# A change to a kernel

A Trainium2 kernel in Tile. Each change is traced through the code before it is run; then its result is given, and at the end why.

## The inputs

From the reference program:

~~~python
kernel_name = 'mk_decoder_postln_d2_seqx_r4_b2f78e'
~~~

The reference program's inputs, by name, type and shape:

~~~text
x: float32 [4, 1024, 256]
ctx_1024: float32 [4, 154, 256]
mask_BxS2_bk0: bool [4, 154]
L0_attn_w_in: float32 [768, 256]
L0_attn_b_in: float32 [768]
L0_attn_w_out: float32 [256, 256]
L0_attn_b_out: float32 [256]
L0_xattn_Wq: float32 [1024, 256]
L0_xattn_bq: float32 [1024]
L0_xattn_Wk: float32 [1024, 256]
L0_xattn_bk: float32 [1024]
L0_xattn_Wv: float32 [1024, 256]
L0_xattn_bv: float32 [1024]
L0_xattn_Wo: float32 [256, 1024]
L0_xattn_bo: float32 [256]
L0_ffn_w1: float32 [1024, 256]
L0_ffn_conv_w: float32 [1024, 1, 3]
L0_ffn_conv_b: float32 [1024]
L0_ffn_w2: float32 [256, 1024]
L1_attn_W_query: float32 [256, 256]
L1_attn_W_key: float32 [256, 256]
L1_attn_W_value: float32 [256, 256]
L1_xattn_Wq: float32 [256, 256]
L1_xattn_bq: float32 [256]
L1_xattn_Wkv: float32 [256, 512]
L1_xattn_bkv: float32 [512]
L1_xattn_Wo: float32 [256, 256]
L1_xattn_bo: float32 [256]
L1_ffn_W_r: float32 [256, 256]
L1_ffn_W_k: float32 [256, 256]
L1_ffn_W_v: float32 [256, 256]
L1_ffn_mu_r: float32 [256]
L1_ffn_mu_k: float32 [256]
~~~

## The kernel

This version passes the check below. Parts that the changes do not touch are left out, as marked.

~~~python
from contextlib import ExitStack
import concourse.bass as bass
import concourse.tile as tile
from concourse import mybir
from concourse.masks import make_causal_mask, make_identity
from concourse._compat import with_exitstack
F32 = mybir.dt.float32
BF16 = mybir.dt.bfloat16
U8 = mybir.dt.uint8
AF = mybir.ActivationFunctionType
ALU = mybir.AluOpType
AX = mybir.AxisListType
PSUM = bass.MemoryType.PSUM
P = 128
NB = 4
S = 1024
E = 256
LK = 154
NC = S // P
# ... lines 20 to 24 left out
def decoder_kernel(ctx: ExitStack, tc: tile.TileContext, a: dict, out: bass.AP):
    nc = tc.nc
    ctx.enter_context(nc.allow_non_contiguous_dma(reason="small strided parameter loads"))
    const = ctx.enter_context(tc.tile_pool(name="const", bufs=1))
    xpool = ctx.enter_context(tc.tile_pool(name="x", bufs=1))
# ... lines 30 to 32 left out
    xwpool = second_weights.enter_context(tc.tile_pool(name="xw", bufs=1))
# ... lines 34 to 46 left out
        return load(src.partition_broadcast(P), [P, src.shape[0]], tag, pool=pool)
    xs = []
# ... lines 49 to 53 left out
    for b in range(NB):
        xs.append(xpool.tile([P, NC, E], F32, tag=f"x{b}", name=f"x{b}"))
# ... lines 56 to 66 left out
    l0x_bq = load(a["L0_xattn_bq"], [P, 8], "xbq", pool=xwpool)
    l0x_bk = load(a["L0_xattn_bk"], [P, 8], "xbk", pool=xwpool)
    l0x_bv = load(a["L0_xattn_bv"], [P, 8], "xbv", pool=xwpool)
    l0x_bo = load_bcast("L0_xattn_bo", "xbo", xwpool)
    ident = const.tile([P, P], F32, tag="ident", name="ident")
# ... lines 72 to 82 left out
    ctxT = const.tile([P, NB, 2, LK], F32, tag="ctxT", name="ctxT")
    for b in range(NB):
        nc.scalar.dma_start(
            out=ctxT[:, b, :, :], in_=a["ctxT"][b].rearrange("(e p) k -> p e k", p=P)
        )
    def layernorm(b, dst=None, c0=0, n=NC, scalar=False):
        xb = xs[b][:, c0 : c0 + n, :]
        st = small.tile([P, NC, nc.vector.BN_STATS_DIM], F32, tag="bnst", name="bnst", bufs=2)
        mv = small.tile([P, NC, nc.vector.BN_AGGR_DIM], F32, tag="bnmv", name="bnmv", bufs=2)
        for c in range(n):
            nc.vector.bn_stats(st[:, c, :], xb[:, c, :])
            nc.vector.bn_aggr(mv[:, c, :], st[:, c, :])
        ve = small.tile([P, NC], F32, tag="ve", name="ve", bufs=2)
        nc.vector.tensor_scalar(ve[:, :n], mv[:, :n, 1], EPS, None, ALU.add)
        rstd = small.tile([P, NC], F32, tag="rstd", name="rstd", bufs=2)
        nc.gpsimd.tensor_tensor(rstd[:, :n], ve[:, :n], neghalf[:, :n], ALU.pow)
        o = xb if dst is None else dst
        if scalar:
            nmr = small.tile([P, NC], F32, tag="nmr", name="nmr", bufs=2)
            nc.vector.scalar_tensor_tensor(nmr[:, :n], mv[:, :n, 0], -1.0, rstd[:, :n], ALU.mult, ALU.mult)
        for c in range(n):
            if scalar:
                nc.scalar.activation(
                    o[:, c, :], xb[:, c, :], AF.Identity, bias=nmr[:, c : c + 1], scale=rstd[:, c : c + 1]
                )
            else:
                nc.vector.tensor_scalar(
                    o[:, c, :], xb[:, c, :], mv[:, c, 0:1], rstd[:, c : c + 1], ALU.subtract, ALU.mult
                )
    def self_attention(wk, pss, psa):
        def pe(ins):
            tc.keep_in_program_order(ins)
        def mm(o, l, r, start, stop):
            pe(nc.tensor.matmul(o, l, r, start=start, stop=stop))
        def bank():
            return pss.tile([P, 512], F32, tag="s", name="s")
        bq4 = wk.tile([P, 2], F32, tag="bq4", name="bq4", bufs=1)
        nc.vector.tensor_scalar(bq4, l0a_bq, 0.25, None, ALU.mult)
# ... lines 121 to 124 left out
        nc.vector.tensor_reduce(
            row16, ident.rearrange("p (g r) -> p g r", g=4)[:, :, 16], AX.X, ALU.add
        )
        kpads, qpads = [], []
        for i in range(3):
            kp = wk.tile([P, S], F32, tag=f"kp{i}", name=f"kp{i}", bufs=1)
            nc.vector.memset(kp, 0.0)
            nc.vector.tensor_scalar(kp, kp, row16, None, ALU.add)
# ... lines 133 to 137 left out
        vts, nmps, nmts = [], [], []
        for i in range(2):
            vt = wk.tile([P, NC, H, 32], F32, tag=f"v{i}", name=f"v{i}", bufs=1)
            nc.gpsimd.memset(vt, 0.0)
            nc.gpsimd.memset(vt[:, :, :, 16:17], 1.0)
            vts.append(vt)
            nmp = wk.tile([P, 4, NC, 3], F32, tag=f"nmp{i}", name=f"nmp{i}", bufs=1)
            nc.gpsimd.memset(nmp, -3.0e38)
            nmps.append(nmp)
            nmt = wk.tile([P, NC, 4, 32], F32, tag=f"nmt{i}", name=f"nmt{i}", bufs=1)
            nc.gpsimd.memset(nmt, 0.0)
            nmts.append(nmt)
        bo2 = wk.tile([P, E], F32, tag="bo2", name="bo2", bufs=1)
        t = bank()
        for e in range(2):
            bvb = wk.tile([P, P], F32, tag="bvb", name="bvb", bufs=1)
            nc.vector.tensor_scalar(bvb, ones, l0a_bv[:, e : e + 1], None, ALU.mult)
            mm(t[:, :E], bvb, l0a_wo[:, e, :], e == 0, e == 1)
        nc.vector.tensor_tensor(bo2, t[:, :E], l0a_bo, ALU.add)
        events = []
        def at(when, f, *args):
            events.append((when, len(events), f, args))
        xTs, ons, sts, qss, pts, accs, ots = {}, {}, {}, {}, {}, {}, {}
        def x_transposed(b, e, q):
            if (e, q) == (0, 0):
                xTs[b] = wk.tile([P, 2, S], F32, tag="xT", name="xT", bufs=1)
            t = bank()
            for j in range(4):
                pe(nc.tensor.transpose(
                    t[:, j * P : (j + 1) * P], xs[b][:, 4 * q + j, e * P : (e + 1) * P], ident
                ))
            (nc.vector.tensor_copy, nc.scalar.copy)[e](xTs[b][:, e, q * 512 : (q + 1) * 512], t)
        def later_x(b):
            pe(load_x(b))
        def values(b, i):
            t = bank()
            for j in range(2):
                c = 2 * i + j
                for e in range(2):
                    mm(
                        t[:, j * E : (j + 1) * E],
                        xTs[b][:, e, c * P : (c + 1) * P],
                        l0a_w[:, e, 2 * E :],
                        e == 0,
                        e == 1,
                    )
            (nc.vector.tensor_copy, nc.scalar.copy)[i % 2](
                vts[b % 2][:, 2 * i : 2 * i + 2, :, 0:16],
                t.rearrange("p (c h d) -> p c h d", c=2, h=H),
            )
        def projected(kind, i, q):
# ... lines 189 to 192 left out
            t = bank()
            for e in range(2):
                mm(
                    t,
                    l0a_w[:, e, w0 + h * P : w0 + (h + 1) * P],
                    xTs[b][:, e, q * 512 : (q + 1) * 512],
# ... lines 199 to 220 left out
        def a_unit(s, u, pair):
            t = [bank() for _ in range(2)]
            qt, kt, nmp = qpads[s % 2], kpads[s % 3], nmps[s % 2]
            rows = [slice(64 * pair + 32 * g, 64 * pair + 32 * g + 32) for g in range(2)]
            rounds = []
            if u < 7:
                for qc, k0, n, c0 in a_units[u]:
                    rounds.append([
                        (
                            t[g][:, c0 : c0 + n], qt[rows[g], qc * P : (qc + 1) * P],
                            kt[rows[g], k0 : k0 + n], True, True,
# ... lines 232 to 234 left out
                def after():
                    for g in range(2):
                        for qc, k0, n, c0 in a_units[u]:
                            i = 2 if k0 else 1
                            nc.vector.tensor_reduce(
                                nmp[:, 2 * pair + g, qc, i : i + 1], t[g][:, c0 : c0 + n], AX.X, ALU.max
                            )
            else:
                q0 = 4 * (u - 7)
                for j in range(4):
                    cols = slice((q0 + j) * P, (q0 + j + 1) * P)
                    rounds.append([
                        (t[g][:, j * P : (j + 1) * P], qt[rows[g], cols], kt[rows[g], cols], j == 0, False)
# ... lines 248 to 258 left out
        def shifted_queries(s):
# ... lines 260 to 264 left out
            for q in range(2):
                t = bank()
                for j in range(4):
                    pe(nc.tensor.transpose(
                        t[:, j * P : (j + 1) * P], nmt[:, 4 * q + j, :, :].rearrange("p g r -> p (g r)"), ident
                    ))
                cols = slice(q * 512, (q + 1) * 512)
                nc.vector.tensor_tensor(qs[:, cols], t, qpads[s % 2][:, cols], ALU.add)
# ... lines 273 to 275 left out
        def width(qh, kc):
            return 512 - P * max(0, kc - 4 * qh)
        def b_unit(s, i, pair):
            qh, pieces = b_sets[i]
            t = [bank() for _ in range(2)]
            kt, qt = kpads[s % 3], qss[s]
            rows = [slice(64 * pair + 32 * g, 64 * pair + 32 * g + 32) for g in range(2)]
            total = sum(width(qh, kc) for kc, _ in pieces)
            rounds = []
            for kc, c0 in pieces:
                n = width(qh, kc)
                rounds.append([
                    (
                        t[g][:, c0 : c0 + n], kt[rows[g], kc * P : (kc + 1) * P],
                        qt[rows[g], (qh + 1) * 512 - n : (qh + 1) * 512], True, True,
# ... lines 291 to 293 left out
            def after():
# ... lines 295 to 297 left out
                for c0 in [c0 for kc, c0 in pieces if kc >= 4 * qh]:
                    v = p[:, :, c0 : c0 + P]
# ... lines 300 to 303 left out
                pts[s, i, pair] = p
            return rounds, after
        def together(*units):
            made = [f(*args) for f, *args in units]
            for r in range(max(len(rounds) for rounds, _ in made)):
                for rounds, _ in made:
# ... lines 310 to 312 left out
            for _, after in reversed(made):
                after()
        def weighted(s, i):
            b, t4 = divmod(s, 4)
            qh, pieces = b_sets[i]
            first, last = i in (0, 3), i in (2, 9)
            if first:
                accs[s, qh] = psa.tile([P, 512], F32, tag="o", name="acc")
            acc = accs[s, qh]
            p2 = [pts.pop((s, i, pair)) for pair in range(2)]
            for kc, c0 in pieces:
                n = width(qh, kc)
                for g in range(4):
                    mm(
                        acc[32 * g : 32 * g + 32, 512 - n : 512],
                        vts[b % 2][:, kc, 4 * t4 + g, :],
                        p2[g // 2][:, g % 2, c0 : c0 + n],
                        first,
                        last,
                    )
            if last:
                if qh == 0:
                    ots[s] = wk.tile([P, S], F32, tag="ot", name="ot")
                nc.scalar.copy(ots[s][:, qh * 512 : (qh + 1) * 512], acc)
        def normalised(s, i):
            b, t4 = divmod(s, 4)
            if t4 == 0 and i == 0:
                ons[b] = wk.tile([P, NC, E], F32, tag="on", name="on", bufs=1)
            ot = ots[s]
            c0 = 4 * i
            on = ons[b][:, :, t4 * 64 : (t4 + 1) * 64].rearrange("p c (g d) -> p c g d", g=4)
            t = bank()
            for j in range(4):
                c = c0 + j
                pe(nc.tensor.transpose(t[:, j * P : (j + 1) * P], ot[:, c * P : (c + 1) * P], ident))
# ... lines 348 to 350 left out
            nc.vector.tensor_tensor(
                on[:, c0 : c0 + 4],
                v[:, :, :, 0:16],
                rs.unsqueeze(3).to_broadcast([P, 4, 4, 16]),
                ALU.mult,
            )
        def turned_back(b, e, q):
            if (e, q) == (0, 0):
                ots[b, "n"] = wk.tile([P, 2, S], F32, tag="onT", name="onT", bufs=1)
            t = bank()
            for j in range(4):
                pe(nc.tensor.transpose(
                    t[:, j * P : (j + 1) * P], ons[b][:, 4 * q + j, e * P : (e + 1) * P], ident
                ))
            nc.scalar.copy(ots[b, "n"][:, e, q * 512 : (q + 1) * 512], t)
        def out_projected(b, i):
            onT = ots[b, "n"]
            t = bank()
# ... lines 369 to 379 left out
            nc.vector.tensor_tensor(
                y, t.rearrange("p (c n) -> p c n", c=2), bo2.unsqueeze(1).to_broadcast([P, 2, E]), ALU.add
            )
            xb = xs[b][:, 2 * i : 2 * i + 2, :]
            nc.vector.scalar_tensor_tensor(xb, y, 0.0, xb, ALU.max, ALU.add)
            nc.vector.scalar_tensor_tensor(xb, y, 0.0, xb, ALU.min, ALU.add)
# ... lines 386 to 388 left out
        for b in range(NB):
            t0 = 4 * b * T
            for i in range(4):
                q, e = divmod(i, 2)
                if b:
                    at(t0 - 2 * T + (3.5, 7.5, 9.5, 11.5)[i], x_transposed, b, e, q)
                else:
                    at(-60 + i + q, x_transposed, b, e, q)
                at(t0 + (i // 2 - 1) * T + (3.5, 7.5)[i % 2], values, b, i)
                at(t0 + 5 * T + 3.5 + 4 * i, turned_back, b, e, q)
                at(t0 + (i // 2 + 7) * T + (11.5, 15.5)[i % 2] if b < 3 else t0 + 6 * T + i, out_projected, b, i)
        for i in range(2 * NB):
# ... lines 401 to 411 left out
        for s in range(4 * NB):
# ... lines 413 to 417 left out
            for i in range(10):
                at((s + 1) * T + (2 * i + 4.5 if i < 8 else 20.1 + 0.3 * (i - 8)), weighted, s, i)
        for s in range(4 * NB + 1):
            for j in range(18):
                units = []
                if s < 4 * NB:
                    units.append((a_unit, s, (7, 8, 0, 1, 2, 3, 4, 5, 6)[j // 2], 1 - j % 2))
                if s > 0:
                    units.append((b_unit, s - 1, j // 2, j % 2))
                at(s * T + 1 + j, together, *units)
            if s > 0:
                at(s * T + 19, together, *[(b_unit, s - 1, 9, pair) for pair in range(2)])
        for _, _, f, args in sorted(events, key=lambda e: e[:2]):
            f(*args)
    with (
        tc.tile_pool(name="l0a", bufs=2) as wk,
        tc.tile_pool(name="ps_l0a", bufs=7, space=PSUM) as pss,
        tc.tile_pool(name="ps_l0o", bufs=1, space=PSUM) as psa,
    ):
        self_attention(wk, pss, psa)
    first_weights.close()
    more_weights = ExitStack()
    xwpool = more_weights.enter_context(tc.tile_pool(name="xw2", bufs=1))
    l0x_wq = load_kxn("L0_xattn_wq", "xw0", xwpool)
    l0x_wv = load_kxn("L0_xattn_wv", "xw2", xwpool)
    l0x_wo = load_kxn("L0_xattn_wo", "xw3", xwpool)
    quantised = {}
    for name, c in (("L0_ffn_w1", 2), ("L0_ffn_w2", 8)):
        quantised[name] = (
# ... lines 447 to 459 stand in the diff
        for i in range(5):
            p = wk.tile([P, 4 * P + 4 * KR], F32, tag=f"p{i}", name=f"p{i}", bufs=1)
            nc.gpsimd.memset(p, 0.0)
            ps.append(p)
        for i in range(2):
            vr = wk.tile([P, 4, P], F32, tag=f"vr{i}", name=f"vr{i}", bufs=1)
            nc.gpsimd.memset(vr, 0.0)
# ... lines 467 to 478 stand in the diff
        xTs, kts, vts, qts, pts, prs, ots, rss = {}, {}, {}, {}, {}, {}, {}, {}
        def weight_quant(name):
            w = wk.tile([P, 2048], F32, tag="wf", name="wf", bufs=1)
            src = a[name].rearrange("(c p) n -> p c n", p=P)
# ... lines 483 to 489 stand in the diff
            sc = small.tile([P, 1], F32, tag="wsc", name="wsc")
            nc.vector.reciprocal(sc, mean)
# ... lines 492 to 506 stand in the diff
            if i == 0:
                kts[b] = wk.tile([P, 8, LK], F32, tag="kt", name="kt")
            t = slot()
            for j in range(4):
                t8 = 4 * i + j
                o = t[:, j // 2, (j % 2) * 256 : (j % 2) * 256 + LK]
                for e in range(2):
                    mm(o, l0x_wk[:, e, t8 * P : (t8 + 1) * P], ctxT[:, b, e, :], e == 0, e == 1)
            nc.vector.tensor_tensor(
                kts[b][:, 4 * i : 4 * i + 4, :],
                t.rearrange("p a (c n) -> p (a c) n", c=2)[:, :, :LK],
# ... lines 518 to 561 stand in the diff
            for i in range(2):
                for g in range(2):
                    rows = slice(64 * g, 64 * g + 64)
                    mm(t[:, g, i, :], qts[s][rows, i, j * P : (j + 1) * P], kts[b][rows, 2 * t4 + i, :], True, True)
            nmx = small.tile([P, 2, 2], F32, tag="nmx", name="nmx")
            ssum = small.tile([P, 2, 2], F32, tag="ssum", name="ssum")
            rs = small.tile([P, 2, 2], F32, tag="rs", name="rs")
            nc.vector.tensor_reduce(nmx.rearrange("p i g -> p g i"), t, AX.X, ALU.max, negate=True)
            u = wk.tile([P, 4, LK], F32, tag="u", name="u", bufs=3)
            for i in range(2):
                for g in range(2):
                    nc.scalar.activation(
                        u[:, 2 * i + g, :], t[:, g, i, :], AF.Exp,
                        bias=nmx[:, i, g : g + 1], accum_out=ssum[:, i, g : g + 1],
                    )
            nc.vector.reciprocal(rs, ssum)
            p = ps[(4 * s + j) % 5]
            rs = rs.rearrange("p i g -> p (i g)")
            for h in range(4):
                nc.gpsimd.tensor_scalar(
                    p[:, h * P : (h + 1) * P], u[:, h, :P], rs[:, h : h + 1], 1.0, ALU.mult, ALU.mult
                )
            nc.gpsimd.tensor_tensor(
                p[:, 4 * P :].rearrange("p (h n) -> p h n", h=4)[:, :, :LR],
                u[:, :, P:],
                rs.unsqueeze(2).to_broadcast([P, 4, LR]),
                ALU.mult,
            )
        def turned(s, j):
            if j == 0:
# ... lines 592 to 663 stand in the diff
    mid_weights = ExitStack()
    mpool = mid_weights.enter_context(tc.tile_pool(name="w3", bufs=1))
    cw = load(a["L0_ffn_conv_w"], [P, 8, 3], "cw", pool=mpool)
    cb = load(a["L0_ffn_conv_b"], [P, 8], "cb", pool=mpool)
    l1a_wqT = load_kxn("L1_attn_W_query", "aw1", mpool)
    l1a_wkT = load_kxn("L1_attn_W_key", "aw2", mpool)
    l1a_wv = load_kxn("L1_attn_W_value", "aw3", mpool)
    l1x_w = load_kxn("L1_xattn_wqkv", "qkv")
    l1x_bq = load(a["L1_xattn_bq"], [P, 4], "bq")
    l1x_bk = load(a["L1_xattn_bk"], [P, 4], "bk")
    l1x_bv = load(a["L1_xattn_bv"], [P, 2], "bv")
    l1x_wo = load_kxn("L1_xattn_wo", "wo")
    l1x_bo = load_bcast("L1_xattn_bo", "bo")
    wr = load_kxn("L1_ffn_W_r", "fw1")
    wkk = load_kxn("L1_ffn_W_k", "fw2")
    wv = load_kxn("L1_ffn_W_v", "fw3")
    mus = load(a["L1_ffn_mu"], [P, 2, 2], "mus")
    def feed_forward_and_attention(wk, pss, pst, psf):
        def pe(ins):
            tc.keep_in_program_order(ins)
        def mm(o, l, r, start, stop):
            pe(nc.tensor.matmul(o, l, r, start=start, stop=stop))
        def slot():
            return pss.tile([P, 2, 512], F32, tag="s", name="s")
        def bank():
            return pst.tile([P, 512], F32, tag="t", name="t")
# ... lines 690 to 700 left out
        def at(when, f, *args):
            events.append((when, len(events), f, args))
        scs, dqs, sc2s, dq2s, xqTs, rows, gts, ams, gqs = {}, {}, {}, {}, {}, {}, {}, {}, {}
        def act_scales(amax, wmean):
            am = small.tile([P, NC], F32, tag="am", name="am", bufs=2)
            nc.vector.tensor_scalar(am, amax, 1e-5, None, ALU.max)
            sc = small.tile([P, NC], F32, tag="sc", name="sc", bufs=4)
            nc.vector.reciprocal(sc, am)
            nc.vector.tensor_scalar(sc, sc, 127.0, None, ALU.mult)
            dq = small.tile([P, NC], F32, tag="dq", name="dq", bufs=4)
            nc.vector.tensor_scalar(dq, am, wmean, 1.0 / 127.0, ALU.mult, ALU.mult)
            return sc, dq
        def token_scales(b):
            amax = small.tile([P, NC], F32, tag="amax", name="amax", bufs=2)
            nc.vector.tensor_reduce(amax, xs[b], AX.X, ALU.max, apply_absolute_value=True)
            scs[b], dqs[b] = act_scales(amax, w1m)
        def quantised_x(b, q):
            if q == 0:
                xqTs[b] = wk.tile([P, 2, S], BF16, tag="xqT", name="xqT", bufs=1)
            ts = [fbank(BF16) for _ in range(2)]
            xr = wk.tile([P, 4, E], F32, tag="xr", name="xr", bufs=1)
            nc.vector.tensor_tensor(
                xr, xs[b][:, 4 * q : 4 * q + 4, :],
                scs[b][:, 4 * q : 4 * q + 4].unsqueeze(2).to_broadcast([P, 4, E]), ALU.mult,
            )
            xq = wk.tile([P, 4, E], BF16, tag="xq", name="xq", bufs=1)
            nc.vector.tensor_scalar(xq, xr, RND, RND, ALU.add, ALU.subtract)
# ... lines 728 to 730 left out
            for e in range(2):
                nc.scalar.copy(xqTs[b][:, e, q * 512 : (q + 1) * 512], ts[e])
        def token_rows(b, kind, tag, q):
            if q == 0:
                rows[b, tag] = wk.tile([P, S], F32, tag=tag, name=tag, bufs=1)
            t = fbank()
            vals = kind[b]
            for j in range(4):
                c = 4 * q + j
                pe(nc.tensor.transpose(
                    t[:, j * P : (j + 1) * P], vals[:, c : c + 1].to_broadcast([P, P]), ident
                ))
            nc.scalar.copy(rows[b, tag][:, q * 512 : (q + 1) * 512], t)
        def hidden(b, hc):
# ... lines 745 to 748 left out
            for q in range(2):
                t = fbank()
                cols = slice(q * 512, (q + 1) * 512)
                for e in range(2):
                    mm(t, w1q[:, e, hc * P : (hc + 1) * P], xqTs[b][:, e, cols], e == 0, e == 1)
                nc.vector.tensor_tensor(
                    ht[:, 1 + q * 512 : 1 + (q + 1) * 512], t, rows[b, "dq"][:, cols], ALU.mult
# ... lines 756 to 760 left out
            nc.vector.scalar_tensor_tensor(g, ht[:, 0:S], cw[:, hc, 0:1], g, ALU.mult, ALU.add)
            nc.vector.scalar_tensor_tensor(g, ht[:, 2 : S + 2], cw[:, hc, 2:3], g, ALU.mult, ALU.add)
# ... lines 763 to 770 left out
        def hidden_scales(b, q):
            if q == 0:
                scs[b, "a"] = small.tile([P, NC], F32, tag="amax2", name="amax2", bufs=2)
            t = fbank()
            for j in range(4):
                c = 4 * q + j
                pe(nc.tensor.transpose(t[:, j * P : (j + 1) * P], ams[b][:, c * P : (c + 1) * P], ident))
# ... lines 778 to 782 left out
        def quantised_hidden(b, hc):
# ... lines 784 to 786 left out
            nc.vector.tensor_tensor(g, g, rows[b, "sc"], ALU.mult)
            nc.vector.tensor_scalar(gqs[b][:, hc, :], g, RND, RND, ALU.add, ALU.subtract)
        def fed_forward(b, k):
# ... lines 790 to 797 left out
            for i in range(2):
                c = 2 * k + i
                xb = xs[b][:, c, :]
                nc.vector.scalar_tensor_tensor(
                    xb, t[:, i * E : (i + 1) * E], dq2s[b][:, c : c + 1], xb, ALU.mult, ALU.add
# ... lines 803 to 806 left out
        def joined_weight():
            t = slot()
# ... lines 809 to 811 left out
            nc.vector.tensor_scalar(am_w, t[:, :, :E], 0.0625, None, ALU.mult)
        xTs, qts, vts, pts, ptTs = {}, {}, {}, {}, {}
        def x_transposed(b, e):
            if e == 0:
                xTs[b] = wk.tile([P, 2, S], F32, tag="xT", name="xT", bufs=1)
            t = slot()
            for c in range(NC):
                pe(nc.tensor.transpose(
                    t[:, c // 4, (c % 4) * P : (c % 4 + 1) * P], xs[b][:, c, e * P : (e + 1) * P], ident
                ))
            nc.scalar.copy(xTs[b][:, e, :], t.rearrange("p a n -> p (a n)"))
        def queries(b, m):
            if m == 0:
                qts[b] = wk.tile([P, 2, S], F32, tag="qt", name="qt", bufs=1)
            t = slot()
            for q in range(2):
                for e in range(2):
                    mm(
                        t[:, q, :], am_w[:, e, m * P : (m + 1) * P], xTs[b][:, e, q * 512 : (q + 1) * 512],
                        e == 0, e == 1,
                    )
            nc.scalar.copy(qts[b][:, m, :], t.rearrange("p a n -> p (a n)"))
        def values(b, i):
            if i == 0:
                vts[b] = wk.tile([P, NC, E], F32, tag="v", name="v", bufs=1)
            t = slot()
            for j in range(4):
                c = 4 * i + j
                for e in range(2):
                    mm(
                        t[:, j // 2, (j % 2) * E : (j % 2 + 1) * E], xTs[b][:, e, c * P : (c + 1) * P],
                        l1a_wv[:, e, :], e == 0, e == 1,
                    )
            nc.scalar.copy(
                vts[b][:, 4 * i : 4 * i + 4, :], t.rearrange("p a (c n) -> p (a c) n", c=2)
            )
        def scores(b, c):
            t = slot()
            for q in range(2):
                for m in range(2):
                    mm(
                        t[:, q, :], xTs[b][:, m, c * P : (c + 1) * P], qts[b][:, m, q * 512 : (q + 1) * 512],
# ... lines 854 to 863 left out
            pts[b, c] = p, rs
        def turned(b, c):
            p, _ = pts[b, c]
            pt = ptTs[b, c] = wk.tile([P, NC, P], F32, tag="pt", name="pt")
            for q in range(2):
                t = bank()
                for j in range(4):
                    i = 4 * q + j
                    pe(nc.tensor.transpose(t[:, j * P : (j + 1) * P], p[:, i * P : (i + 1) * P], ident))
                nc.scalar.copy(pt[:, 4 * q : 4 * q + 4, :], t.rearrange("p (j n) -> p j n", j=4))
        def weighted(b, c):
            _, rs = pts.pop((b, c))
            pt = ptTs.pop((b, c))
            y = bank()
            for i in range(NC):
                mm(y[:, :E], pt[:, i, :], vts[b][:, i, :], i == 0, i == NC - 1)
            nc.vector.scalar_tensor_tensor(
                xs[b][:, c, :], y[:, :E], rs, xs[b][:, c, :], ALU.mult, ALU.add
            )
            if c % 4 == 3:
                layernorm(b, None, c - 3, 4, True)
        T = 100
        at(T - 5, joined_weight)
        for b in range(NB):
# ... lines 888 to 902 left out
            for e in range(2):
                at(t0 + 1.5 * e, x_transposed, b, e)
                at(t0 + 3 + 4 * e, queries, b, e)
                at(t0 + 11 + 4 * e, values, b, e)
            for c in range(NC):
                at(t0 + 19 + 9 * c, scores, b, c)
                at(t0 + 19 + 9 * c + 11, turned, b, c)
                at(t0 + 19 + 9 * c + 14, weighted, b, c)
        for _, _, f, args in sorted(events, key=lambda e: e[:2]):
            f(*args)
    with (
        tc.tile_pool(name="mid", bufs=2) as wk,
        tc.tile_pool(name="ps_ms", bufs=2, space=PSUM) as pss,
        tc.tile_pool(name="ps_mt", bufs=2, space=PSUM) as pst,
        tc.tile_pool(name="ps_mf", bufs=2, space=PSUM) as psf,
    ):
        feed_forward_and_attention(wk, pss, pst, psf)
    mid_weights.close()
    def cross_attention_and_feed_forward(wk, pss, psa):
        def pe(ins):
            tc.keep_in_program_order(ins)
        def mm(o, l, r, start, stop):
            pe(nc.tensor.matmul(o, l, r, start=start, stop=stop))
        def bank():
            return pss.tile([P, 512], F32, tag="s", name="s")
        LR = LK - P
        KR = 32
        bq4 = wk.tile([P, 4], F32, tag="bq4", name="bq4", bufs=1)
        nc.vector.tensor_scalar(bq4, l1x_bq, 0.25, None, ALU.mult)
# ... lines 932 to 934 left out
        vts, vrs, krs, nmts = [], [], [], []
        for i in range(2):
# ... lines 937 to 939 left out
            vts.append(vt)
            vr = wk.tile([P, 4, P], F32, tag=f"vr{i}", name=f"vr{i}", bufs=1)
            nc.gpsimd.memset(vr, 0.0)
            for g in range(4):
                nc.gpsimd.memset(vr[KR * g : KR * g + LR, :, KR * g + 16 : KR * g + 17], 1.0)
            vrs.append(vr)
# ... lines 946 to 948 left out
            nmt = wk.tile([P, NC, 4, 32], F32, tag=f"nmt{i}", name=f"nmt{i}", bufs=1)
            nc.gpsimd.memset(nmt, 0.0)
            nmts.append(nmt)
        bo2 = wk.tile([P, E], F32, tag="bo2", name="bo2", bufs=1)
        t = bank()
        for e in range(2):
            bvb = wk.tile([P, P], F32, tag="bvb", name="bvb", bufs=1)
            nc.vector.tensor_scalar(bvb, ones, l1x_bv[:, e : e + 1], None, ALU.mult)
            mm(t[:, :E], bvb, l1x_wo[:, e, :], e == 0, e == 1)
        nc.vector.tensor_tensor(bo2, t[:, :E], l1x_bo, ALU.add)
        events = []
        def at(when, f, *args):
            events.append((when, len(events), f, args))
        xTs, bos, mfs, ons, kts, qts, pts, ots = {}, {}, {}, {}, {}, {}, {}, {}
        def mask(b):
# ... lines 964 to 966 left out
            nc.vector.tensor_scalar(mf, m8, NEG, None, ALU.mult)
# ... lines 968 to 972 left out
            nc.vector.tensor_scalar(nan0, nan0, 0.0, None, ALU.mult)
            bos[b] = wk.tile([P, E], F32, tag="bo", name="bo")
            nc.vector.tensor_scalar(bos[b], bo2, nan0, None, ALU.add)
        def x_transposed(b, e, q):
            if (e, q) == (0, 0):
                xTs[b] = wk.tile([P, 2, S], F32, tag="xT", name="xT", bufs=1)
            t = bank()
            for j in range(4):
                pe(nc.tensor.transpose(
                    t[:, j * P : (j + 1) * P], xs[b][:, 4 * q + j, e * P : (e + 1) * P], ident
                ))
            (nc.vector.tensor_copy, nc.scalar.copy)[e](xTs[b][:, e, q * 512 : (q + 1) * 512], t)
        def keys(b, i):
# ... lines 986 to 988 left out
            t = bank()
            for j in range(2):
                t4 = 2 * i + j
                o = t[:, j * 256 : j * 256 + LK]
                w0 = 512 + t4 * P
                for e in range(2):
                    mm(o, l1x_w[:, e, w0 : w0 + P], ctxT[:, b, e, :], e == 0, False)
                mm(o, sel, mfs[b], False, True)
            tiles = slice(2 * i, 2 * i + 2)
            nc.vector.tensor_tensor(
# ... lines 999 to 1001 left out
                ALU.add,
            )
            for g in range(4):
                rows = slice(32 * g, 32 * g + 32)
                nc.gpsimd.tensor_copy(krs[b % 2][rows, tiles, KR * g : KR * g + LR], kt[rows, tiles, P:])
        def values(b):
            t = bank()
            wv = l1x_w[:, :, 1024 : 1024 + E]
            for e in range(2):
                mm(t[:, :E], ctxT[:, b, e, :P], wv[:, e, :], e == 0, e == 1)
            nc.scalar.copy(vts[b % 2][:, :, 0:16], t[:, :E].rearrange("p (h d) -> p h d", h=H))
        def last_values(b):
            t = bank()
            wv = l1x_w[:, :, 1024 : 1024 + E]
            for e in range(2):
                for g in range(4):
                    mm(
                        t[KR * g : KR * g + LR, :64].rearrange("p (t d) -> p t d", d=16),
                        ctxT[:, b, e, P:],
# ... lines 1021 to 1024 left out
            for g in range(4):
                rows = slice(KR * g, KR * g + LR)
# ... lines 1027 to 1030 left out
        def queries(s, q):
            b, t4 = divmod(s, 4)
            if q == 0:
                qts[s] = wk.tile([P, S], F32, tag="qt", name="qt", bufs=3)
            t = bank()
            cols = slice(q * 512, (q + 1) * 512)
            for e in range(2):
                mm(t, l1x_w[:, e, t4 * P : (t4 + 1) * P], xTs[b][:, e, cols], e == 0, e == 1)
            nc.scalar.activation(qts[s][:, cols], t, AF.Identity, bias=bq4[:, t4 : t4 + 1], scale=0.25)
        def highest(s, u):
            b, t4 = divmod(s, 4)
            chunks = range(3 * u, min(3 * u + 3, NC))
            ts = [bank() for _ in range(4)]
            for i, c in enumerate(chunks):
                for g in range(4):
                    rows = slice(32 * g, 32 * g + 32)
# ... lines 1047 to 1057 left out
        def shifted(s, q):
# ... lines 1059 to 1064 left out
            qt = qts[s][:, q * 512 : (q + 1) * 512]
            nc.vector.tensor_tensor(qt, t, qt, ALU.add)
        def main_scores(s, qh):
            b, t4 = divmod(s, 4)
            ts = [bank() for _ in range(4)]
            for g in range(4):
                rows = slice(32 * g, 32 * g + 32)
# ... lines 1072 to 1075 left out
        def last_scores(s, qh):
            b, t4 = divmod(s, 4)
            t = bank()
            mm(t, krs[b % 2][:, t4, :], qts[s][:, qh * 512 : qh * 512 + 512], True, True)
            p = pts[s, qh, 4] = wk.tile([P, 512], F32, tag="pr", name="pr", bufs=3)
            nc.scalar.activation(p, t, AF.Exp)
        def weighted(s, qh):
            b, t4 = divmod(s, 4)
            acc = psa.tile([P, 512], F32, tag="o", name="acc")
            for g in range(4):
                mm(
                    acc[32 * g : 32 * g + 32, :], vts[b % 2][:, 4 * t4 + g, :], pts.pop((s, qh, g)),
                    True, False,
                )
            mm(acc, vrs[b % 2][:, t4, :], pts.pop((s, qh, 4)), False, True)
            if qh == 0:
                ots[s] = wk.tile([P, S], F32, tag="ot", name="ot")
            nc.scalar.copy(ots[s][:, qh * 512 : (qh + 1) * 512], acc)
        def normalised(s, i):
            b, t4 = divmod(s, 4)
            if t4 == 0 and i == 0:
                ons[b] = wk.tile([P, NC, E], F32, tag="on", name="on", bufs=1)
            c0 = 4 * i
# ... lines 1099 to 1112 left out
        def turned(b, e, q):
            if (e, q) == (0, 0):
                ots[b, "n"] = wk.tile([P, 2, S], F32, tag="onT", name="onT", bufs=1)
# ... lines 1116 to 1121 left out
        def out_projected(b, i):
# ... lines 1123 to 1131 left out
            xb = xs[b][:, 2 * i : 2 * i + 2, :]
# ... lines 1133 to 1135 left out
        def biased(b, c):
# ... lines 1137 to 1167 left out
        def fed_forward(b, k):
# ... lines 1169 to 1179 left out
            xb = xs[b][:, 2 * k : 2 * k + 2, :]
            nc.gpsimd.tensor_tensor(xb, xb, th.rearrange("p (c n) -> p c n", c=2), ALU.add)
            if k % 2:
                c0 = 2 * k - 2
# ... lines 1184 to 1225 left out
        for _, _, f, args in sorted(events, key=lambda e: e[:2]):
            f(*args)
    with (
        tc.tile_pool(name="l1x", bufs=2) as wk,
        tc.tile_pool(name="ps_l1x", bufs=7, space=PSUM) as pss,
        tc.tile_pool(name="ps_l1y", bufs=1, space=PSUM) as psa,
# ... lines 1232 to 1296 left out
~~~

## The check

Each version is built for the chip and then run in the instruction-level simulator with its race detector on. The run must end, and the outputs must be finite and agree with the reference within bounds. A version can fail by a data race, a semaphore race, a deadlock, NaN or inf, wrong values, a read of memory that it has not written, or a refusal by the build. The simulator fills memory that was never written with NaN and refuses most reads of bytes that still belong to an earlier tile. Tile gives a tile its slot at its first write; tiles of one tag take their slots in the order in which the code first writes them, while other ready work may be reordered; a deadlock over slots is found when the kernel is built. The race detector takes semaphore waits and drains, with what follows from them, as order. Queue order serves between TensorE's matmuls and transposes, except in the row-tile case below; on another engine it does not order a compute instruction's write after an earlier compute instruction's read, whatever the distance. It also counts as data races, when nothing orders them, two engines on one PSUM bank and 32-partition quadrant, reads included; two matmuls from different row tiles of one tiling mode into one bank and quadrant; and two Pool instructions in which different Q7 cores both read or both write the same 16 partitions, the cores being counted from each operand's start partition. A wait on an engine's compute instruction covers its earlier compute instructions. Most reads of SBUF or PSUM bytes last written under another tensor's name are refused, padding included.

## Change 1, to the kernel above

~~~diff
--- before.py
+++ after.py
@@ -447,13 +447,15 @@
             fpool.tile([P, c, 2048 // c], BF16, tag=name, name=name),
             fpool.tile([P, 1], F32, tag=name + "_mean", name=name + "_mean"),
         )
-    def wide_cross_attention(wk, pss, pst, pso):
+    def wide_cross_attention(wk, pss, pst):
         def pe(ins):
             tc.keep_in_program_order(ins)
         def mm(o, l, r, start, stop):
             pe(nc.tensor.matmul(o, l, r, start=start, stop=stop))
         def slot():
             return pss.tile([P, 2, 512], F32, tag="s", name="s")
+        def bank():
+            return pst.tile([P, 512], F32, tag="t", name="t")
         LR = LK - P
         KR = 32
         ps, vrs = [], []
@@ -467,12 +469,12 @@
             vrs.append(vr)
         bo2 = wk.tile([P, E], F32, tag="bo2", name="bo2", bufs=1)
         def output_bias():
-            t = slot()
+            t = bank()
             for p8 in range(8):
-                bvb = wk.tile([P, P], F32, tag="bvb", name="bvb")
+                bvb = wk.tile([P, P], F32, tag="bvb", name="bvb", bufs=1)
                 nc.vector.tensor_scalar(bvb, ones, l0x_bv[:, p8 : p8 + 1], None, ALU.mult)
-                mm(t[:, 0, :E], bvb, l0x_wo[:, p8, :], p8 == 0, p8 == 7)
-            nc.vector.tensor_tensor(bo2, t[:, 0, :E], l0x_bo, ALU.add)
+                mm(t[:, :E], bvb, l0x_wo[:, p8, :], p8 == 0, p8 == 7)
+            nc.vector.tensor_tensor(bo2, t[:, :E], l0x_bo, ALU.add)
         events = []
         def at(when, f, *args):
             events.append((when, len(events), f, args))
@@ -483,7 +485,7 @@
             nc.sync.dma_start(out=w.rearrange("p (c n) -> p c n", c=src.shape[1]), in_=src)
             asum = small.tile([P, 1], F32, tag="asum", name="asum")
             nc.vector.tensor_reduce(asum, w, AX.X, ALU.add, apply_absolute_value=True)
-            t = pst.tile([P, 512], F32, tag="t", name="t")
+            t = bank()
             pe(nc.tensor.matmul(t[:, 0:1], ones, asum, start=True, stop=True))
             wq, mean = quantised[name]
             nc.vector.tensor_scalar(mean, t[:, 0:1], 1.0 / (P * 2048), 1e-5, ALU.mult, ALU.max)
@@ -492,15 +494,15 @@
             nc.vector.tensor_scalar(w, w, sc, RND, ALU.mult, ALU.add)
             nc.vector.tensor_scalar(w, w, RND, 1.0, ALU.subtract, ALU.min)
             nc.gpsimd.tensor_scalar(wq.rearrange("p c n -> p (c n)"), w, -1.0, 0.0, ALU.max, ALU.add)
-        def x_transposed(b, e):
-            if e == 0:
+        def x_transposed(b, e, q):
+            if (e, q) == (0, 0):
                 xTs[b] = wk.tile([P, 2, S], F32, tag="xT", name="xT")
-            t = slot()
-            for c in range(NC):
+            t = bank()
+            for j in range(4):
                 pe(nc.tensor.transpose(
-                    t[:, c // 4, (c % 4) * P : (c % 4 + 1) * P], xs[b][:, c, e * P : (e + 1) * P], ident
+                    t[:, j * P : (j + 1) * P], xs[b][:, 4 * q + j, e * P : (e + 1) * P], ident
                 ))
-            (nc.vector.tensor_copy, nc.scalar.copy)[e](xTs[b][:, e, :], t.rearrange("p a n -> p (a n)"))
+            (nc.vector.tensor_copy, nc.scalar.copy)[e](xTs[b][:, e, q * 512 : (q + 1) * 512], t)
         def biased(b, c):
             nc.gpsimd.tensor_tensor(xs[b][:, c, :], xs[b][:, c, :], bo2, ALU.add)
         def keys(b, i):
@@ -518,44 +520,37 @@
                 l0x_bk[:, 4 * i : 4 * i + 4].unsqueeze(2).to_broadcast([P, 4, LK]),
                 ALU.add,
             )
-        def values(b):
-            vts[b] = wk.tile([P, 16, 64], F32, tag="v", name="v")
-            t = slot()
-            for n in range(2):
-                for e in range(2):
-                    mm(t[:, n, :], ctxT[:, b, e, :P], l0x_wv[:, e, n * 512 : (n + 1) * 512], e == 0, e == 1)
-            nc.scalar.copy(vts[b].rearrange("p h d -> p (h d)"), t.rearrange("p a n -> p (a n)"))
+        def values(b, n):
+            if n == 0:
+                vts[b] = wk.tile([P, 16, 64], F32, tag="v", name="v")
+            t = bank()
+            for e in range(2):
+                mm(t, ctxT[:, b, e, :P], l0x_wv[:, e, n * 512 : (n + 1) * 512], e == 0, e == 1)
+            nc.scalar.copy(vts[b][:, 8 * n : 8 * n + 8, :].rearrange("p h d -> p (h d)"), t)
         def last_values(b):
-            t = slot()
+            t = bank()
             wv = l0x_wv.rearrange("p e (t g d) -> p e g t d", g=4, d=64)
             for e in range(2):
                 for g in range(4):
                     mm(
-                        t[KR * g : KR * g + LR, 0, :256].rearrange("p (t d) -> p t d", d=64),
+                        t[KR * g : KR * g + LR, :256].rearrange("p (t d) -> p t d", d=64),
                         ctxT[:, b, e, P:], wv[:, e, g], e == 0, e == 1,
                     )
             for g in range(4):
                 rows = slice(KR * g, KR * g + LR)
                 (nc.vector.tensor_copy, nc.scalar.copy)[g % 2](
                     vrs[b % 2][rows, :, 64 * (g % 2) : 64 * (g % 2) + 64],
-                    t[rows, 0, :256].rearrange("p (t d) -> p t d", d=64),
+                    t[rows, :256].rearrange("p (t d) -> p t d", d=64),
                 )
-        def queries(s):
+        def queries(s, i):
             b, qh, t4 = s // 8, s // 4 % 2, s % 4
-            qts[s] = wk.tile([P, 2, 512], F32, tag="qt", name="qt")
-            t = slot()
-            for i in range(2):
-                t8 = 2 * t4 + i
-                for e in range(2):
-                    mm(
-                        t[:, i, :], l0x_wq[:, e, t8 * P : (t8 + 1) * P], xTs[b][:, e, qh * 512 : qh * 512 + 512],
-                        e == 0, e == 1,
-                    )
-            for i in range(2):
-                t8 = 2 * t4 + i
-                nc.vector.tensor_scalar(
-                    qts[s][:, i, :], t[:, i, :], l0x_bq[:, t8 : t8 + 1], 0.125, ALU.add, ALU.mult
-                )
+            if i == 0:
+                qts[s] = wk.tile([P, 2, 512], F32, tag="qt", name="qt")
+            t = bank()
+            t8 = 2 * t4 + i
+            for e in range(2):
+                mm(t, l0x_wq[:, e, t8 * P : (t8 + 1) * P], xTs[b][:, e, qh * 512 : qh * 512 + 512], e == 0, e == 1)
+            nc.vector.tensor_scalar(qts[s][:, i, :], t, l0x_bq[:, t8 : t8 + 1], 0.125, ALU.add, ALU.mult)
         def scores(s, j):
             b, t4 = s // 8, s % 4
             t = slot().rearrange("p g (i n) -> p g i n", i=2)[:, :, :, :LK]
@@ -592,72 +587,64 @@
                 pts[s] = wk.tile([P, 4, 512], F32, tag="pt", name="pt")
                 prs[s] = wk.tile([P, 512], F32, tag="pr", name="pr")
             p = ps[(4 * s + j) % 5]
-            t = pst.tile([P, 512], F32, tag="t", name="t")
+            t = bank()
             for h in range(4):
                 pe(nc.tensor.transpose(t[:, h * P : (h + 1) * P], p[:, h * P : (h + 1) * P], ident))
             nc.vector.tensor_copy(pts[s][:, :, j * P : (j + 1) * P], t.rearrange("p (h n) -> p h n", h=4))
-            t = pst.tile([P, 512], F32, tag="t", name="t")
+            t = bank()
             pe(nc.tensor.transpose(t[:, :P], p[:, 4 * P :], ident))
-            nc.vector.tensor_copy(prs[s][:, j * P : (j + 1) * P], t[:, :P])
-        def weighted(s):
+            nc.scalar.copy(prs[s][:, j * P : (j + 1) * P], t[:, :P])
+        def weighted(s, i):
             b, t4 = s // 8, s % 4
-            pt, pr = pts.pop(s), prs.pop(s)
-            o2 = [pso.tile([P, 512], F32, tag="o", name="o") for _ in range(2)]
-            for i in range(2):
-                for g in range(2):
-                    h = 4 * t4 + 2 * i + g
-                    mm(o2[i][64 * g : 64 * g + 64, :], vts[b][:, h, :], pt[:, 2 * i + g, :], True, False)
-            for i in range(2):
-                rows = slice(64 * i, 64 * i + 64)
-                mm(o2[i], vrs[b % 2][rows, t4, :], pr[rows, :], False, True)
-            for i in range(2):
-                ots[s, i] = wk.tile([P, 512], F32, tag="ot", name="ot", bufs=12)
-                nc.scalar.copy(ots[s, i], o2[i])
+            pt, pr = pts[s], prs[s]
+            o = bank()
+            for g in range(2):
+                mm(o[64 * g : 64 * g + 64, :], vts[b][:, 4 * t4 + 2 * i + g, :], pt[:, 2 * i + g, :], True, False)
+            rows = slice(64 * i, 64 * i + 64)
+            mm(o, vrs[b % 2][rows, t4, :], pr[rows, :], False, True)
+            ots[s, i] = wk.tile([P, 512], F32, tag="ot", name="ot", bufs=15)
+            nc.scalar.copy(ots[s, i], o)
         def out_projected(b, qh, k):
-            t = pso.tile([P, 512], F32, tag="o", name="o")
-            c0 = 4 * qh + 2 * k
-            for c in range(2):
-                for t8 in range(8):
-                    ot = ots[8 * b + 4 * qh + t8 // 2, t8 % 2]
-                    mm(
-                        t[:, c * E : (c + 1) * E], ot[:, (2 * k + c) * P : (2 * k + c + 1) * P],
-                        l0x_wo[:, t8, :], t8 == 0, t8 == 7,
-                    )
-            xb = xs[b][:, c0 : c0 + 2, :]
-            nc.vector.tensor_tensor(xb, t.rearrange("p (c n) -> p c n", c=2), xb, ALU.add)
-            if k == 1:
+            t = bank()
+            c = 4 * qh + k
+            for t8 in range(8):
+                ot = ots[8 * b + 4 * qh + t8 // 2, t8 % 2]
+                mm(t[:, :E], ot[:, k * P : (k + 1) * P], l0x_wo[:, t8, :], t8 == 0, t8 == 7)
+            nc.vector.tensor_tensor(xs[b][:, c, :], t[:, :E], xs[b][:, c, :], ALU.add)
+            if k == 3:
                 layernorm(b, None, 4 * qh, 4)
-        at(3.5, output_bias)
+        at(5.7, output_bias)
         at(36.5, weight_quant, "L0_ffn_w1")
         at(68.5, weight_quant, "L0_ffn_w2")
         for b in range(NB):
             t0 = 32 * b
-            at(t0 - 9.5, x_transposed, b, 0)
-            at(t0 - 8.5, x_transposed, b, 1)
+            for i in range(4):
+                at(t0 - 9.5 + i, x_transposed, b, i % 2, i // 2)
             for c in range(NC):
-                at(t0 + 4 + c, biased, b, c)
-            at(t0 - 7.5, keys, b, 0)
-            at(t0 - 6.5, keys, b, 1)
-            at(t0 - 5.5, values, b)
-            at(t0 - 1.4, last_values, b)
+                at(t0 + 6 + c, biased, b, c)
+            for i in range(2):
+                at(t0 - 5.7 + 2 * i, keys, b, i)
+                at(t0 + 0.5 + i, values, b, i)
+            at(t0 + 2.5, last_values, b)
         for s in range(8 * NB):
-            at(4 * s - 1.6, queries, s)
             for j in range(4):
                 at(4 * s + j, scores, s, j)
                 at(4 * s + j + 2.4, turned, s, j)
-            at(4 * s + 6.7, weighted, s)
+            for i in range(2):
+                at(4 * s - 3.4 + 2 * i, queries, s, i)
+                at(4 * s + 7.6 + 2 * i, weighted, s, i)
             if s % 4 == 3:
-                for k in range(2):
-                    at(4 * s + 8.2 + k, out_projected, s // 8, s // 4 % 2, k)
+                for k in range(4):
+                    last = s == 8 * NB - 1
+                    at(4 * s + (9.7 + k if last else (14.45, 18.45, 22.45, 24.45)[k]), out_projected, s // 8, s // 4 % 2, k)
         for _, _, f, args in sorted(events, key=lambda e: e[:2]):
             f(*args)
     with (
         tc.tile_pool(name="l0x", bufs=2) as wk,
         tc.tile_pool(name="ps_l0x", bufs=2, space=PSUM) as pss,
-        tc.tile_pool(name="ps_l0t", bufs=2, space=PSUM) as pst,
-        tc.tile_pool(name="ps_l0y", bufs=2, space=PSUM) as pso,
+        tc.tile_pool(name="ps_l0t", bufs=4, space=PSUM) as pst,
     ):
-        wide_cross_attention(wk, pss, pst, pso)
+        wide_cross_attention(wk, pss, pst)
     more_weights.close()
     second_weights.close()
     wpool = ctx.enter_context(tc.tile_pool(name="w2", bufs=1))
~~~

### Trace

1. Hunks in order.
 - The signature loses `pso`; `bank()` is added on `pst`, tag "t", one 2 KiB PSUM bank.
 - `output_bias`: slot becomes bank; `bvb` goes to `bufs=1`.
 - `weight_quant`: uses `bank()`.
 - `x_transposed`: split into four calls (e, q), one bank each.
 - `values`: split by n. `last_values`: bank. `queries`: split by i.
 - `turned`: banks; the `prs` copy moves from VectorE to ScalarE.
 - `weighted`: split by i; `pop` becomes a plain lookup; "ot" goes from 12 to 15 buffers.
 - `out_projected`: one chunk per call, k = 0..3; layernorm at k == 3.
 - Event times: changed for nearly every kind of call.
 - Pools: `ps_l0t` goes to 4 buffers; `ps_l0y` is removed.

2. PSUM total. "s" is [P, 2, 512] fp32, two banks, times 2 buffers = 4 banks. "t" is one bank times 4 = 4. The sum is 8, equal to the 8 banks; before it was 4 + 2 + 2. It fits. No remaining printed line uses `pso`, and the diff covers this whole function apart from printed context.

3. SBUF growth. "ot" gains 3 × 2048 = 6144 B and "bvb" loses 512 B, net 5632 B. Bytes of `l0x`: p 12800, vr 4096, bo2 1024, bvb 512, xT 16384, wf 8192, kt 9856, v 8192, qt 8192, pt 16384, pr 4096, u 7392, ot 30720; sum 127840. Outside it: xs 32768; wq, wv and wo 24576; wk 8192 (from its shape in `keys`); the xattn biases about 1120; quantised weights about 8256; ident, ones and ctxT 5952. The running total is about 208.7 thousand bytes. The Trainium skill's SBUF page leaves about 208 KiB = 212992 B after descriptor scratch. About 4.2 KB remains for `small` and hidden constants. The visible `small` tiles are tens of entries of 4 to 192 B, near 1 to 2 KB, and a possible causal mask is 512 B. The declarations of `small` and part of `const` are left out, so the total cannot be closed exactly; the visible figures fit narrowly.

4. Does "ot" wrap before its readers? For group m (s = 4m..4m+3), writes fall at 16m + 7.6, 9.6, 11.6, ..., 21.6: eight tiles. Readers `out_projected` use s = 4m+3, so 16m + 12 + (14.45, 18.45, 22.45, 24.45) = 26.45, 30.45, 34.45, 36.45. The next group's tiles come at 16m + 23.6, 25.6, ..., 35.6 (seven), then 37.6. Up to 36.45 exactly 8 + 7 = 15 tiles are live. The sixteenth, at 37.6, needs the first slot, last read at 36.45, which is earlier in program order. With m = 0: tile 16 is (7, 1) at 28 + 9.6 = 37.6, after k = 3 at 36.45. The count is exact and no cycle forms.

5. The last group. `last` holds for s = 31: times 133.7 to 136.7. `weighted(31, 1)` is at 124 + 9.6 = 133.6, just earlier, so `ots[31, 1]` exists. For m = 6 the last read is at 108 + 24.45 = 132.45, before the slot is needed again at 133.6. It closes.

6. `pts` and `prs` with 2 buffers. First write of s is at 4s + 2.4 (`turned(s, 0)`), last read at 4s + 9.6 (`weighted(s, 1)`). Tile s + 2 is first written at 4s + 10.4. `turned(s, 3)` is at 4s + 5.4, before `weighted(s, 0)` at 4s + 7.6. Leaving the dict entries behind does not hold a tile, since releases follow accessors.

7. `qts`, 2 buffers. Writes at 4s − 3.4 and 4s − 1.4; reads 4s to 4s + 3; tile s + 2 starts at 4s + 4.6. `scores(s, 0)` reads both i halves, both written by 4s − 1.4. It closes.

8. `xTs`. Calls for i = 0..3 give (e, q) = (0,0), (1,0), (0,1), (1,1) at t0 − 9.5 to − 6.5. The creating case comes first. All four quarters precede `queries(8b, 0)` at t0 − 3.4. The last reader is t0 + 26.6; tile b + 2 comes at t0 + 54.5.

9. `kts` at t0 − 5.7 and − 3.7, first read at t0. Last read is t0 + 31, tile b + 2 at t0 + 58.3. `vts` at t0 + 0.5 and 1.5, first read at t0 + 7.6, last at t0 + 37.6, tile b + 2 at t0 + 64.5. `last_values` at t0 + 2.5 writes `vrs[b % 2]`; its previous user b − 2 ends at t0 − 26.4, and its own first reader is t0 + 7.6. Batch b − 1 still reads the other parity until t0 + 5.6. No stale value.

10. Could `biased` meet an unwritten `bo2`, or disturb `x_transposed`? `output_bias` is at 5.7, `biased(0, 0)` at 6. Transposes for b end at t0 − 6.5, so they take x without the bias, as before. `biased` runs t0 + 6 to 13; the first `out_projected` of b is t0 + 26.45. The order transpose, bias, add, layernorm holds.

11. Does layernorm see finished chunks? Chunks are c = 4qh + k; `layernorm(b, None, 4 * qh, 4)` follows k = 3, the last of four. Each chunk sums eight t8 terms into `t[:, :E]` with start at 0 and stop at 7. For qh = 1, chunks 4..7. The arithmetic matches the old two-chunk form.

12. `weighted` in one bank. g = 0 and g = 1 write partitions 0–63 and 64–127 with start, then one matmul over all 128 partitions with start False adds. The Trainium skill's PSUM page says first_mm clears only the quadrants written, so the second start leaves the first half's bits set, and the third matmul accumulates on both. Could row tiles collide? The first two contract 128 rows with 64 output columns; the third contracts 64 rows at 64i with 128 columns, so they are not different row tiles of one tiling mode. The i = 0 and i = 1 tails, which are such a pair, go to separate tiles; a reused bank passes through the ScalarE copy and its release first.

13. Other "t" users. `last_values` fills rows 32g..32g+25 and reads only those rows and 256 columns; VectorE and ScalarE take different quadrants. `x_transposed` fills 4 × 128 = 512 columns before copying all. `values` fills all 512. `turned` reads `t[:, :P]`, written by one transpose. No unwritten PSUM is read. ScalarE may read PSUM and write SBUF, so the moved copy is legal.

14. Deadlock through "t" or `bvb`? Each bank is filled and drained inside one call, `turned` taking two in turn, so four never stay held. Drains need SBUF slots freed by earlier events (steps 4, 6–9). `bvb` with one buffer: scalar write p8 + 1 waits for matmul p8, which waits only on write p8. No cycle.

15. Forecast. The tightest new access is the sixteenth "ot" write, closed by the k = 3 read at 36.45 before 37.6. No ordering, value or legality fault was found; the residual risk is the SBUF total of step 3, where hidden constants decide the last few KB. A pass is forecast.

Verdict before the run: it passes the check (chance of passing: 85 in 100).

### Result

The version passed the check.

## Why change 1 passed

A near version read memory that it had not written, or went out of bounds:

~~~text
RuntimeError: Attempt to read data for sbuf tensor bo2_7657 (id: 519) accessed memory that's potentially conflicting with
  - v0_155 (line 140, id: 36)
~~~

From that version to this one:

~~~diff
--- before.py
+++ after.py
@@ -622,5 +622,5 @@
                 at(t0 - 9.5 + i, x_transposed, b, i % 2, i // 2)
             for c in range(NC):
-                at(t0 + 5 + c, biased, b, c)
+                at(t0 + 6 + c, biased, b, c)
             for i in range(2):
                 at(t0 - 5.7 + 2 * i, keys, b, i)
~~~

The ordering that decides is on `bo2`. It is written only by the last line of `output_bias`, which the change moves from 3.5 to `at(5.7, output_bias)`. Its reader is `biased`, which adds `bo2` to x. Calls are emitted in order of their event times, and Tile can make a read wait only for a write that comes earlier in the code.

The passing version has `at(t0 + 6 + c, biased, b, c)`. For b = 0, c = 0 that is 6, which is 0.3 after 5.7, so every `biased` call follows the write.

The near version has `t0 + 5 + c`, so `biased(0, 0)` sits at 5, ahead of `output_bias`. Only that call is early, since c = 1 is at 6. The message fits: reading `bo2_7657` touched bytes still recorded as `v0_155`, likely the `v0` tile of the earlier self-attention pool. The check's stated rule decides the case: most reads of bytes that still belong to an earlier tile are refused.

Another close spot is "ot" with 15 buffers. Eight tiles of one group plus seven of the next are live until the k = 3 read at 16m + 36.45, and the sixteenth is first written at 16m + 37.6. No run shows 14 buffers failing (not run).

On a chip. No chip run of this version is shown, and a pass in the simulator leaves that open.

The trace in hindsight. The forecast was right. Step 10 decided it: it sets `output_bias` at 5.7 against `biased(0, 0)` at 6, the very pair the near version reverses. Step 15 wrongly named the "ot" reuse as tightest: it has 1.15 to spare, while step 10's pair has 0.3 and step 5's 133.6 against 133.7 has 0.1. The "ot" counts in steps 4 and 5 recompute correctly.

Another statement is false. Step 14 says matmul p8 "waits only on write p8"; it also reads `l0x_wo[:, p8, :]`, which a load fills, and the first one needs a slot for `t`. The absence of a cycle still stands.

Step 3 rested on left-out declarations of `small` and constants: its visible sum of 208704 B leaves about 4,100 B of about 212,800. The pass settles that the space fits.

To carry over. When a change retimes a one-off producer in an event-sorted schedule, compare its new time with the earliest consumer's at the first indices, here 5.7 against `t0 + 6 + c` at b = 0, c = 0.
